# Edge-softmax pipeline: cap rows broadcast by DMA instead of through the PE, one-hot in one instruction, scans moved one turn later, LayerNorm Newton steps moved to ScalarE

A Trainium2 kernel in raw Bass, reviewed for correctness before it was run.

## The reference

~~~python
import numpy as np
import jax
import jax.numpy as jnp
def _softmax(x, axis=-1):
    return jax.nn.softmax(x, axis=axis)
def _gelu(x):
    return jax.nn.gelu(x, approximate=True)
def _silu(x):
    return jax.nn.silu(x)
def _sigmoid(x):
    return jax.nn.sigmoid(x)
def _layernorm(x, axis=-1, eps=1e-05):
    m = jnp.mean(x, axis=axis, keepdims=True)
    v = jnp.var(x, axis=axis, keepdims=True)
    return (x - m) / jnp.sqrt(v + eps)
def _scatter_add(tgt, idx, src, axis=0):
    return tgt.at[idx].add(src)
def _segment_sum(src, seg, n):
    return jax.ops.segment_sum(src, seg, n)
kernel_name = 'mk_gnn_preln_d1_gnn_r8_282afd'
def setup_inputs(seed: int=0):
    np.random.seed(seed)
    _w = jnp.asarray
    def _rec_inputs():
        import jax
        import jax.numpy as jnp
        _gk = jax.random.key(seed)
        x = -0.000202 + 1 * jax.random.normal(jax.random.fold_in(_gk, 1), (6250, 128), jnp.float32)
        _s = jax.random.randint(jax.random.fold_in(_gk, 2), (50000,), 0, 6250, jnp.int32)
        _d = jax.random.randint(jax.random.fold_in(_gk, 3), (50000,), 0, 6250, jnp.int32)
        _loop = jnp.arange(6250, dtype=jnp.int32)
        src = jnp.concatenate([_s, _d, _loop])
        dst = jnp.concatenate([_d, _s, _loop])
        _o = jnp.argsort(dst, stable=True)
        src = src[_o]
        dst = dst[_o]
        edge_attr_128 = -5.16925e-05 + 1.00005 * jax.random.normal(jax.random.fold_in(_gk, 11), (106250, 128), jnp.float32)
        return (x, src, dst, edge_attr_128)
    x, src, dst, edge_attr_128 = _rec_inputs()
    def _L0_gnn_setup():
        import jax, jax.numpy as jnp
        import numpy as np
        N, E, H = (6250, 100000, 128)
        EPS = 1e-07
        BN_EPS = 1e-05
        LN_EPS = 1e-05
        key = jax.random.key(seed)
        ks = jax.random.split(key, 12)
        return dict(h=jax.random.normal(ks[0], (N, H), jnp.float32), edge_index=jax.random.randint(ks[1], (2, E), 0, N, dtype=jnp.int32), edge_attr=jax.random.normal(ks[2], (E, H), jnp.float32), bn_weight=1.0 + 0.1 * jax.random.normal(ks[3], (H,), jnp.float32), bn_bias=0.1 * jax.random.normal(ks[4], (H,), jnp.float32), bn_mean=0.1 * jax.random.normal(ks[5], (H,), jnp.float32), bn_var=jax.random.uniform(ks[6], (H,), jnp.float32, 0.5, 1.5), t=jnp.array(1.0, jnp.float32), W1=jax.random.normal(ks[7], (H, 2 * H), jnp.float32) / np.float32(np.sqrt(H)), b1=jnp.zeros((2 * H,), jnp.float32), ln_weight=jnp.ones((2 * H,), jnp.float32), ln_bias=jnp.zeros((2 * H,), jnp.float32), W2=jax.random.normal(ks[8], (2 * H, H), jnp.float32) / np.float32(np.sqrt(2 * H)), b2=jnp.zeros((H,), jnp.float32))
    _L0_gnn_all = _L0_gnn_setup()
    _L0_gnn_in = {k: v for k, v in _L0_gnn_all.items() if k in ('bn_weight', 'bn_bias', 'bn_mean', 'bn_var', 't', 'W1', 'b1', 'ln_weight', 'ln_bias', 'W2', 'b2')}
    del _L0_gnn_all
    return {'x': x, 'src': src, 'dst': dst, 'edge_attr_128': edge_attr_128, 'L0_gnn_bn_weight': _L0_gnn_in['bn_weight'], 'L0_gnn_bn_bias': _L0_gnn_in['bn_bias'], 'L0_gnn_bn_mean': _L0_gnn_in['bn_mean'], 'L0_gnn_bn_var': _L0_gnn_in['bn_var'], 'L0_gnn_t': _L0_gnn_in['t'], 'L0_gnn_W1': _L0_gnn_in['W1'], 'L0_gnn_b1': _L0_gnn_in['b1'], 'L0_gnn_ln_weight': _L0_gnn_in['ln_weight'], 'L0_gnn_ln_bias': _L0_gnn_in['ln_bias'], 'L0_gnn_W2': _L0_gnn_in['W2'], 'L0_gnn_b2': _L0_gnn_in['b2']}
def reference(x, src, dst, edge_attr_128, L0_gnn_bn_weight, L0_gnn_bn_bias, L0_gnn_bn_mean, L0_gnn_bn_var, L0_gnn_t, L0_gnn_W1, L0_gnn_b1, L0_gnn_ln_weight, L0_gnn_ln_bias, L0_gnn_W2, L0_gnn_b2):
    import jax
    import jax.numpy as jnp
    def _L0_gnn_ref(h, edge_index, edge_attr, bn_weight, bn_bias, bn_mean, bn_var, t, W1, b1, ln_weight, ln_bias, W2, b2):
        import jax, jax.numpy as jnp
        import numpy as np
        N, E, H = (6250, 100000, 128)
        EPS = 1e-07
        BN_EPS = 1e-05
        LN_EPS = 1e-05
        x = h
        hn = (x - bn_mean) * jax.lax.rsqrt(bn_var + BN_EPS) * bn_weight + bn_bias
        hn = jax.nn.relu(hn)
        src, dst = (edge_index[0], edge_index[1])
        msg = jax.nn.relu(hn[src] + edge_attr) + EPS
        logits = msg * t
        seg_max = jax.ops.segment_max(jax.lax.stop_gradient(logits), dst, num_segments=N)
        seg_max = jnp.where(jnp.isfinite(seg_max), seg_max, 0.0)
        ex = jnp.exp(logits - seg_max[dst])
        denom = jax.ops.segment_sum(ex, dst, num_segments=N)
        alpha = ex / (denom[dst] + 1e-16)
        agg = jax.ops.segment_sum(msg * alpha, dst, num_segments=N)
        out = agg + hn
        y = out @ W1 + b1
        mu = y.mean(-1, keepdims=True)
        var = ((y - mu) ** 2).mean(-1, keepdims=True)
        y = (y - mu) * jax.lax.rsqrt(var + LN_EPS) * ln_weight + ln_bias
        y = jax.nn.relu(y)
        y = y @ W2 + b2
        return x + y
    edge_index = jnp.stack([src, dst])
    h = jnp.maximum(_layernorm(x, axis=-1), 0.0)
    x = x + _L0_gnn_ref(h, edge_index, edge_attr_128, L0_gnn_bn_weight, L0_gnn_bn_bias, L0_gnn_bn_mean, L0_gnn_bn_var, L0_gnn_t, L0_gnn_W1, L0_gnn_b1, L0_gnn_ln_weight, L0_gnn_ln_bias, L0_gnn_W2, L0_gnn_b2)
    return x
_drawn_inputs = setup_inputs
def setup_inputs(seed=0):
    import zlib
    import numpy as np
    out = dict(_drawn_inputs(seed))
    spreads = {'L0_gnn_b1': (0.0, 0.385),
     'L0_gnn_ln_weight': (1.0, 0.2),
     'L0_gnn_ln_bias': (0.0, 0.1),
     'L0_gnn_b2': (0.0, 0.1)}
    factors = {}
    for name, (base, spread) in spreads.items():
        noise = np.random.default_rng([zlib.crc32(name.encode()), seed]).standard_normal(out[name].shape)
        drawn = base * np.exp(spread * noise) if base else spread * noise
        out[name] = jnp.asarray(drawn.astype(out[name].dtype))
    for name, factor in factors.items():
        out[name] = (out[name] * factor).astype(out[name].dtype)
    return out
~~~

## The kernel before

This version passed the check below.

~~~python
import concourse.bass as bass
from concourse import mybir
from contextlib import ExitStack
FP32 = mybir.dt.float32
BF16 = mybir.dt.bfloat16
I32 = mybir.dt.int32
ALU = mybir.AluOpType
ACT = mybir.ActivationFunctionType
AX = mybir.AxisListType
P = 128
N = 6250
E = 106250
H = 128
H2 = 2 * H
T = 13
CE = T * P
K = -(-E // CE)
EP = K * CE
SLOTS = 6
CAPS = 3
DEPTH = 4
LOOPS = (K - SLOTS) // SLOTS
NB = 8
RB = EP // P // NB
NW = 6250 + P
BIG = 1.5e38
SMEPS = 1e-7
BNEPS = 1e-5
LNEPS = 1e-5
def build(nc, x, src, dst, ea, bn_w, bn_b, bn_m, bn_v, t_in, W1, b1, ln_w, ln_b, W2, b2, out):
    hn_dram = nc.dram_tensor("hn_rows", (N, H), FP32).ap()
    xh_dram = nc.dram_tensor("xh_rows", (N, H), FP32).ap()
    cap_dram = nc.dram_tensor("cap_row", (EP + 1,), BF16).ap()
    ctx = ExitStack()
    with ctx:
        def sb(name, shape, dt=FP32):
            return ctx.enter_context(nc.sbuf_tensor(name, shape, dt))
        def sem(name):
            return ctx.enter_context(nc.semaphore(name))
        ident = sb("ident", [P, P])
        iota = sb("iota", [P, P])
        ones_row = sb("ones_row", [1, P])
        ones_row16 = sb("ones_row16", [1, P], BF16)
        ones_col = sb("ones_col", [P, 1])
        bnp = sb("bnp", [P, 4, H])
        bnA = sb("bnA", [P, H])
        bnB = sb("bnB", [P, H])
        tcol = sb("tcol", [P, 1])
        w1s = sb("w1s", [P, H2])
        w2s = sb("w2s", [P, 2, H])
        b1s = sb("b1s", [1, H2])
        b2s = sb("b2s", [1, H])
        lncol = sb("lncol", [P, 2, 2])
        capw = sb("capw", [RB, NB, P], BF16)
        cap0w = sb("cap0w", [1, 1], BF16)
        srcT = sb("srcT", [P, K * T])
        dstT = sb("dstT", [P, K * T])
        dl = sb("dl", [P, K, T])
        nbf = sb("nbf", [P, K])
        nbi = sb("nbi", [1, K], I32)
        nbc = sb("nbc", [1, K], I32)
        bad = sb("bad", [P, 8])
        badi = sb("badi", [1, 1], I32)
        gidx = sb("gidx", [P, SLOTS, T], I32)
        S = sb("S", [P, SLOTS, T, H])
        capr = sb("capr", [1, CAPS, CE + 1], BF16)
        cap = sb("cap", [P, 2, CE + 1], BF16)
        zT = sb("zT", [P, 2, CE])
        MM = sb("MM", [P, 4, CE])
        Mf, Mb = MM[:, 0:2, :], MM[:, 2:4, :]
        ex = sb("ex", [P, 2, T, H])
        OH = sb("OH", [P, 2, T, P])
        def early(t, a):
            return t[0:RB, :, :, :].rearrange("r a j c -> r (a j c)")[:, 0:a * NB * P]
        idx_i = early(ex, 3).bitcast(I32).rearrange("r (a b p) -> r a b p", a=3, b=NB)
        idx_f = early(OH, 3).rearrange("r (a b p) -> r a b p", a=3, b=NB)
        cmp_f = early(ex, 1).rearrange("r (b p) -> r b p", b=NB)
        carry = sb("carry", [P, SLOTS, 2])
        fac = sb("fac", [P, SLOTS])
        tab = sb("tab", [P, 2, NW])
        xw = sb("xw", [P, 2, H])
        hw = sb("hw", [P, 2, H])
        oT = sb("oT", [P, 4, P])
        st = sb("st", [P, 6])
        xst = sb("xst", [P, T, 6])
        xmv = sb("xmv", [P, 4, T, 2])
        xrs = sb("xrs", [P, 4, T])
        xnm = sb("xnm", [P, 4, T])
        mv = sb("mv", [P, 8])
        mvi = sb("mvi", [P, 2], I32)
        yn = sb("yn", [P, H2])
        h2 = sb("h2", [P, 2, P])
        res = sb("res", [P, 2, H])
        def pb(name):
            return ctx.enter_context(nc.psum_tensor(name, [P, 512], FP32))
        ping = [pb("ping0"), pb("ping1")]
        MT = ctx.enter_context(nc.psum_tensor("MT", [P, 2048], FP32))
        DN = pb("DN")
        PM = pb("PM")
        s_turn_sp = sem("sync_waited")
        s_turn_gp = sem("gpsimd_waited")
        s_turn_dve = sem("vector_waited")
        s_idx = sem("idx_rows_loaded")
        s_bn = sem("bn_loaded")
        s_x = [sem(f"x_piece_loaded{q}") for q in range(4)]
        s_xvar = sem("x_variance_ready")
        s_xsd = sem("x_std_ready")
        s_xsc = sem("x_scale_ready")
        s_h = sem("h_piece_ready")
        s_xh = sem("x_plus_h_ready")
        s_xhp = [sem(f"x_plus_h_stored{q}") for q in range(4)]
        s_par = sem("mlp_params_loaded")
        s_win = sem("window_steps")
        s_capw = sem("cap_row_stored")
        s_const = sem("constants_ready")
        s_dve = sem("dve_steps")
        s_act = sem("act_steps")
        s_std = sem("bn_std_ready")
        s_ab = sem("bn_affine_ready")
        s_abT = sem("bn_affine_transposed")
        s_abc = sem("bn_columns_ready")
        s_aff = sem("hn_affine_done")
        s_hn = sem("hn_piece_ready")
        s_hnp = sem("hn_stored")
        s_if = sem("idx_float_ready")
        s_capc = sem("cap_rows_ready")
        s_iT = sem("idx_transposed")
        s_iTc = sem("idx_transposes_copied")
        s_nbp = sem("window_bases_broadcast")
        s_nb = sem("window_bases_ready")
        s_ea = [sem(f"edge_attr_loaded{q}") for q in range(SLOTS)]
        s_tail = sem("edge_attr_tail_loaded")
        s_capr = [sem(f"cap_loaded{q}") for q in range(CAPS)]
        s_gi = sem("gather_idx_ready")
        s_g = [sem(f"gathered{q}") for q in range(SLOTS)]
        s_relu = sem("relu_done")
        s_unit = sem("psum_unit_ready")
        s_evac = sem("psum_unit_evacuated")
        s_fwd = sem("forward_max_done")
        s_scan = sem("scans_done")
        s_cm = sem("carry_min_done")
        s_gap = sem("carry_gap_ready")
        s_mT = sem("max_transposed")
        s_d = sem("logit_gap_ready")
        s_fac = sem("carry_factor_ready")
        s_exp = sem("exp_done")
        s_p = sem("weighted_msg_ready")
        s_sum = sem("sums_ready")
        s_mrg = sem("chunk_merged")
        s_tab0 = sem("tables_cleared")
        s_xw = [sem(f"window_loaded{q}") for q in range(2)]
        s_bad = sem("general_path_flag_ready")
        s_xT = sem("x_window_transposed")
        s_hT = sem("hn_window_ready")
        s_o = sem("mlp_input_ready")
        s_y = sem("hidden_ready")
        s_var = sem("ln_stats_ready")
        s_sd = sem("ln_std_ready")
        s_nrm = sem("ln_scale_ready")
        s_yn = sem("hidden_normalised")
        s_yT = sem("hidden_transposed")
        s_h2 = sem("hidden_activated")
        s_o2 = sem("mlp_output_ready")
        s_res = sem("result_ready")
        s_out = sem("result_stored")
        XQ, XJ = 4, N // P // 4
        XT = N - XQ * XJ * P
        tiles = [XJ, XJ, XJ, XJ + 1]
        xq = [S[:, q, 0:tiles[q], :] for q in range(XQ)]
        hbuf = (Mf[:, 0, :], Mf[:, 1, :], Mb[:, 0, :], Mb[:, 1, :])
        hq = [hbuf[q][:, 0:tiles[q] * H].rearrange("p (j c) -> p j c", c=H) for q in range(XQ)]
        def piece(rows, q):
            return rows[0:XQ * XJ * P, :].rearrange("(p q j) c -> q p j c", p=P, q=XQ)[q]
        class Chunk:
            def __init__(self, i, u):
                self.i, self.u = i + u // SLOTS, u % SLOTS
                self.k = self.i * SLOTS + self.u
                self.slot, self.par = self.u, self.u % 2
                self.peeled = isinstance(i, int)
            def back(self, n):
                return Chunk(self.i, self.u - n)
            def exists(self):
                return not self.peeled or 0 <= self.k < K
            def rounds(self, m):
                return self.i * (SLOTS // m) + self.u // m + 1
        def turns(eng, body, loops=LOOPS):
            for u in range(SLOTS):
                body(Chunk(0, u))
            with eng.Fori(1, loops + 1) as i:
                for u in range(SLOTS):
                    body(Chunk(i, u))
            for k in range((loops + 1) * SLOTS, K + DEPTH):
                body(Chunk(k // SLOTS, k % SLOTS))
        def wait_count(eng, s, n):
            if not isinstance(n, int) or n > 0:
                eng.wait_ge(s, n)
        flat = "p a b -> p (a b)"
        tiles_flat = "p j c -> p (j c)"
        dn = DN[:, 0:2 * P].rearrange("p (a n) -> p a n", a=2)
        def of(t, k):
            return t[0:1, k:k + 1] if isinstance(k, int) else t[0:1, bass.ds(k, 1)]
        block = ctx.enter_context(nc.Block())
        @block.sync
        def _(sp):
            for q in range(XQ):
                sp.dma_start(xq[q][:, 0:XJ, :], piece(x, q)).then_inc(s_x[q], 16)
            sp.dma_start(xq[XQ - 1][0:XT, XJ, :], x[N - XT:N, :]).then_inc(s_x[XQ - 1], 16)
            sp.dma_start(xq[XQ - 1][XT:P, XJ, :], x[0:P - XT, :]).then_inc(s_x[XQ - 1], 16)
            for q, v in enumerate((bn_w, bn_b, bn_m, bn_v)):
                sp.dma_start(bnp[:, q, :], v.rearrange("(a n) -> a n", a=1).to_broadcast([P, H])).then_inc(s_bn, 16)
            FULL = (NB - 1) * RB * P
            last_rows = (E - FULL) // P
            sp.wait_ge(s_const, 1)
            for a, (arr, o) in enumerate(((src, 0), (dst, 0), (dst, 1))):
                sp.dma_start(idx_i[:, a, 0:NB - 1, :],
                             arr[o:o + FULL].rearrange("(b r p) -> r b p", b=NB - 1, r=RB)).then_inc(s_idx, 16)
                sp.dma_start(idx_i[0:last_rows, a, NB - 1, :],
                             arr[FULL + o:FULL + o + last_rows * P].rearrange("(r p) -> r p", p=P)).then_inc(s_idx, 16)
                rest = E - FULL - last_rows * P - o
                sp.dma_start(idx_i[last_rows:last_rows + 1, a, NB - 1, 0:rest],
                             arr[E - rest:E].rearrange("(a n) -> a n", a=1)).then_inc(s_idx, 16)
            with nc.allow_non_contiguous_dma(reason="small parameter columns"):
                sp.dma_start(tcol[:, :], t_in.rearrange("(a n) -> a n", a=1).to_broadcast([P, 1])).then_inc(s_par, 16)
                sp.dma_start(lncol[:, 0, :], ln_w.rearrange("(h c) -> c h", c=H)).then_inc(s_par, 16)
                sp.dma_start(lncol[:, 1, :], ln_b.rearrange("(h c) -> c h", c=H)).then_inc(s_par, 16)
            sp.dma_start(w1s[:, :], W1).then_inc(s_par, 16)
            sp.dma_start(w2s[:, :, :], W2.rearrange("(h p) n -> p h n", p=P)).then_inc(s_par, 16)
            sp.dma_start(b1s[:, :], b1.rearrange("(a n) -> a n", a=1)).then_inc(s_par, 16)
            sp.dma_start(b2s[:, :], b2.rearrange("(a n) -> a n", a=1)).then_inc(s_par, 16)
            sp.wait_ge(s_capc, 1)
            for b in range(NB):
                sp.dma_start(cap_dram[1 + b * RB * P:1 + (b + 1) * RB * P].rearrange("(r p) -> r p", p=P),
                             capw[:, b, :]).then_inc(s_capw, 16)
            sp.dma_start(cap_dram[0:1].rearrange("(a n) -> a n", a=1), cap0w[:, :]).then_inc(s_capw, 16)
            def load_edges(c):
                if c.peeled and c.k == K - 1:
                    base = c.k * CE
                    full = (E - base) // P
                    rest = E - base - full * P
                    sp.dma_start(S[:, c.slot, 0:full, :],
                                 ea[base:base + full * P, :].rearrange("(j p) c -> p j c", p=P)).then_inc(s_tail, 16)
                    sp.dma_start(S[0:rest, c.slot, full, :], ea[E - rest:E, :]).then_inc(s_tail, 16)
                    sp.dma_start(S[rest:P, c.slot, full, :], ea[0:P - rest, :]).then_inc(s_tail, 16)
                    for j in range(full + 1, T):
                        sp.dma_start(S[:, c.slot, j, :], ea[0:P, :]).then_inc(s_tail, 16)
                else:
                    sp.dma_start(S[:, c.slot, :, :],
                                 ea[bass.ds(c.k * CE, CE), :].rearrange("(j p) c -> p j c", p=P)).then_inc(s_ea[c.slot], 16)
            def load_cap(c):
                sp.dma_start(capr[0:1, c.u % CAPS, :],
                             cap_dram[bass.ds(c.k * CE, CE + 1)].rearrange("(a n) -> a n", a=1)).then_inc(s_capr[c.u % CAPS], 16)
            for q in range(XQ):
                sp.wait_ge(s_xh, q + 1)
                sp.dma_start(piece(xh_dram, q), xq[q][:, 0:XJ, :]).then_inc(s_xhp[q], 16)
                if q == XQ - 1:
                    sp.dma_start(xh_dram[N - XT:N, :], xq[q][0:XT, XJ, :]).then_inc(s_xhp[q], 16)
                sp.wait_ge(s_hn, q + 1)
                sp.dma_start(piece(hn_dram, q), hq[q][:, 0:XJ, :]).then_inc(s_hnp, 16)
                if q == XQ - 1:
                    sp.dma_start(hn_dram[N - XT:N, :], hq[q][0:XT, XJ, :]).then_inc(s_hnp, 16)
                sp.wait_ge(s_xhp[q], 16 if q < XQ - 1 else 32)
                load_edges(Chunk(0, q))
            for u in range(XQ, SLOTS):
                load_edges(Chunk(0, u))
            sp.wait_ge(s_capw, 16 * (NB + 1))
            load_cap(Chunk(0, 0))
            load_cap(Chunk(0, 1))
            sp.wait_ge(s_hnp, 16 * (XQ + 1))
            sp.wait_ge(s_nb, 1)
            def wait(s, n):
                if not isinstance(n, int) or n > 0:
                    sp.wait_ge(s, n)
                    sp.sem_inc(s_turn_sp, 1)
            def turn(c):
                w = c.back(4)
                if w.exists():
                    store_window(w.k, w.par, sp.value_load(of(nbc, w.k), min_val=0, max_val=N - P))
                w = c.back(2)
                if w.exists():
                    wait(s_res, w.k - 1)
                    load_window(w.par, sp.value_load(of(nbc, w.k), min_val=0, max_val=N - P))
                n = c.back(-2)
                if n.exists():
                    wait(s_evac, 8 * (n.k - 2))
                    load_cap(n)
                n = c.back(2 - SLOTS)
                if n.exists() and not (n.peeled and n.k < SLOTS):
                    wait(s_sum, n.k - SLOTS + 1)
                    load_edges(n)
            def load_window(par, base):
                sp.dma_start(xw[:, par, :], xh_dram[bass.ds(base, P), :]).then_inc(s_xw[par], 16)
                sp.dma_start(hw[:, par, :], hn_dram[bass.ds(base, P), :]).then_inc(s_xw[par], 16)
            def store_window(w, par, base):
                wait(s_out, 16 * w)
                wait(s_res, w + 1)
                sp.dma_start(out[bass.ds(base, P), :], res[:, par, :]).then_inc(s_out, 16)
            turns(sp, turn, LOOPS - 1)
            sp.wait_ge(s_out, 16 * K)
        @block.gpsimd
        def _(gp):
            gp.memset(idx_i[:, 0, NB - 1, :], 0)
            gp.memset(idx_i[:, 1:3, NB - 1, :], N).then_inc(s_const, 1)
            gp.memset(ident[:, :], 0.0).then_inc(s_const, 1)
            gp.wait_ge(s_const, 2)
            gp.affine_select(out=ident[:, :], in_=ident[:, :], compare_op=ALU.not_equal, fill=1.0, base=0,
                             pattern=[[-1, P]], channel_multiplier=1).then_inc(s_const, 1)
            gp.iota(iota[:, :], [[1, P]], base=0, channel_multiplier=0,
                    allow_small_or_imprecise_dtypes=True).then_inc(s_const, 1)
            gp.memset(ones_row[:, :], 1.0)
            gp.memset(ones_row16[:, :], 1.0)
            gp.memset(cap0w[:, :], -BIG)
            gp.memset(ones_col[:, :], 1.0).then_inc(s_const, 1)
            gp.memset(tab[:, :, :], 0.0).then_inc(s_tab0, 1)
            for q in range(XQ):
                gp.wait_ge(s_h, q + 1)
                gp.tensor_tensor(xq[q], xq[q], hq[q], ALU.add).then_inc(s_xh, 1)
            gp.wait_ge(s_hnp, 16 * (XQ + 1))
            def turn(c):
                if not c.exists():
                    return
                gp.wait_ge(s_gi, c.k + 1)
                if c.peeled and c.k == K - 1:
                    gp.wait_ge(s_tail, 16 * (3 + T - 1 - (E - c.k * CE) // P))
                else:
                    gp.wait_ge(s_ea[c.slot], 16 * c.rounds(SLOTS))
                gp.sem_inc(s_turn_gp, 1)
                for j in range(T):
                    gp.indirect_dma_start(S[:, c.slot, j, :], None, hn_dram[:, :],
                                          bass.IndirectOffsetOnAxis(ap=gidx[:, c.slot, j:j + 1], axis=0),
                                          compute_op=ALU.add).then_inc(s_g[c.slot], 16)
            turns(gp, turn)
        @block.scalar
        def _(act):
            act.wait_ge(s_std, 1)
            act.activation(bnp[:, 3, :], bnp[:, 3, :], ACT.Sqrt).then_inc(s_std, 1)
            def normalise(q):
                act.wait_ge(s_xvar, q + 1)
                act.activation(xrs[:, q, 0:tiles[q]], xmv[:, q, 0:tiles[q], 1], ACT.Sqrt).then_inc(s_xsd, 1)
                act.wait_ge(s_xsc, q + 1)
                for j in range(tiles[q]):
                    ins = act.activation(hq[q][:, j, :], xq[q][:, j, :], ACT.Relu,
                                         bias=xnm[:, q, j:j + 1], scale=xrs[:, q, j:j + 1])
                ins.then_inc(s_h, 1)
            def relu_hn(q):
                act.wait_ge(s_aff, q + 1)
                act.activation(hq[q], hq[q], ACT.Relu).then_inc(s_hn, 1)
            normalise(0)
            for q in range(1, XQ):
                normalise(q)
                relu_hn(q - 1)
            relu_hn(XQ - 1)
            act.wait_ge(s_iTc, 2)
            def indices(c):
                act.activation(gidx[:, c.slot, :], srcT[:, bass.ds(c.k * T, T)], ACT.Copy).then_inc(s_gi, 1)
            for u in range(SLOTS):
                indices(Chunk(0, u))
            act.wait_ge(s_par, 16 * 7)
            def stage1(c):
                act.wait_ge(s_g[c.slot], 16 * T * c.rounds(SLOTS))
                act.activation(S[:, c.slot, :, :], S[:, c.slot, :, :], ACT.Relu).then_inc(s_relu, 1)
                if c.back(-SLOTS).exists():
                    indices(c.back(-SLOTS))
                wait_count(act, s_gap, c.k - 1)
                for u in range(8):
                    g = u // 2
                    act.wait_ge(s_unit, c.k * 8 + u + 1)
                    if u % 2 == 0:
                        n = min(512, CE + 1 - 512 * g)
                        act.activation(cap[:, c.par, 512 * g:512 * g + n], ping[0][:, 0:n], ACT.Copy).then_inc(s_evac, 1)
                    else:
                        n = min(512, CE - 512 * g)
                        act.activation(zT[:, c.par, 512 * g:512 * g + n], ping[1][:, 0:n], ACT.Copy,
                                       scale=tcol[:, 0:1]).then_inc(s_evac, 1)
            def stage2(c):
                act.wait_ge(s_gap, c.k + 1)
                act.activation(fac[:, c.slot:c.slot + 1], carry[:, c.slot, 1:2], ACT.Exp).then_inc(s_fac, 1)
                act.wait_ge(s_d, c.k + 1)
                act.activation(ex[:, c.par, :, :], ex[:, c.par, :, :], ACT.Exp).then_inc(s_exp, 1)
            def hidden_normalise(w):
                act.wait_ge(s_nrm, w + 1)
                act.activation(yn[:, :], PM[:, 0:H2], ACT.Identity, bias=mv[:, 4:5], scale=mv[:, 3:4]).then_inc(s_yn, 1)
            def hidden_activate(w):
                act.wait_ge(s_yT, w + 1)
                for h in range(2):
                    ins = act.activation(h2[:, h, :], PM[:, 256 + 128 * h:384 + 128 * h], ACT.Relu,
                                         bias=lncol[:, 1, h:h + 1], scale=lncol[:, 0, h:h + 1])
                ins.then_inc(s_h2, 1)
            def turn(c):
                if c.back(4).exists():
                    hidden_activate(c.back(4).k)
                if c.exists():
                    stage1(c)
                if c.back(1).exists():
                    stage2(c.back(1))
                if c.back(3).exists():
                    hidden_normalise(c.back(3).k)
            turns(act, turn, LOOPS - 1)
        @block.vector
        def _(v):
            count = [0]
            def link(ins):
                count[0] += 1
                ins.then_inc(s_dve, 1)
                v.wait_ge(s_dve, count[0])
            v.wait_ge(s_bn, 64)
            v.tensor_scalar(bnp[:, 3, :], bnp[:, 3, :], BNEPS, None, ALU.add).then_inc(s_std, 1)
            def stats(q):
                v.wait_ge(s_x[q], 16 if q < XQ - 1 else 48)
                for j in range(tiles[q]):
                    ins = v.bn_stats(xst[:, j, :], xq[q][:, j, :])
                link(ins)
                for j in range(tiles[q]):
                    ins = v.bn_aggr(xmv[:, q, j, :], xst[:, j, :])
                link(ins)
                n = tiles[q]
                v.tensor_scalar(xmv[:, q, 0:n, 1], xmv[:, q, 0:n, 1], LNEPS, None, ALU.add).then_inc(s_xvar, 1)
                v.wait_ge(s_xsd, q + 1)
                link(v.reciprocal(xrs[:, q, 0:n], xrs[:, q, 0:n]))
                v.scalar_tensor_tensor(xnm[:, q, 0:n], xmv[:, q, 0:n, 0], -1.0, xrs[:, q, 0:n], ALU.mult, ALU.mult).then_inc(s_xsc, 1)
            def affine(q):
                v.wait_ge(s_xh, q + 1)
                bA = bnA[:, :].rearrange("p (a c) -> p a c", a=1).to_broadcast([P, tiles[q], H])
                bB = bnB[:, :].rearrange("p (a c) -> p a c", a=1).to_broadcast([P, tiles[q], H])
                link(v.tensor_tensor(hq[q], hq[q], bA, ALU.mult))
                v.tensor_tensor(hq[q], hq[q], bB, ALU.add).then_inc(s_aff, 1)
            stats(0)
            v.wait_ge(s_std, 2)
            link(v.reciprocal(bnp[:, 3, :], bnp[:, 3, :]))
            link(v.tensor_tensor(bnA[:, :], bnp[:, 3, :], bnp[:, 0, :], ALU.mult))
            link(v.tensor_tensor(bnB[:, :], bnp[:, 2, :], bnA[:, :], ALU.mult))
            link(v.tensor_tensor(bnB[:, :], bnp[:, 1, :], bnB[:, :], ALU.subtract))
            stats(1)
            v.wait_ge(s_idx, 16 * 9)
            v.tensor_copy(idx_f, idx_i).then_inc(s_if, 1)
            v.wait_ge(s_if, 1)
            affine(0)
            link(v.tensor_tensor(cmp_f, idx_f[:, 2, :, :], idx_f[:, 1, :, :], ALU.is_equal))
            v.tensor_scalar(capw[:, :, :], cmp_f, 0.5, 2 * BIG, ALU.subtract, ALU.mult).then_inc(s_capc, 1)
            stats(2)
            affine(1)
            v.wait_ge(s_iT, 1)
            for a, column in enumerate((srcT, dstT)):
                for b in range(2):
                    o = 1024 * a + 512 * b
                    v.tensor_copy(column[:, b * 4 * RB:(b + 1) * 4 * RB], MT[:, o:o + 4 * RB]).then_inc(s_iTc, 1)
            stats(3)
            affine(2)
            affine(3)
            v.wait_ge(s_nbp, 1)
            link(v.tensor_copy(nbf[:, :], PM[:, 0:K]))
            v.tensor_copy(nbi[:, :], nbf[0:1, :])
            v.tensor_scalar(nbc[:, :], nbf[0:1, :], float(N - P), None, ALU.min)
            v.wait_ge(s_iTc, 4)
            v.tensor_tensor(dl[:, :, :], dstT[:, :].rearrange("p (k j) -> p k j", j=T),
                            nbf[:, :].rearrange("p (k a) -> p k a", a=1).to_broadcast([P, K, T]),
                            ALU.subtract).then_inc(s_nb, 1)
            v.wait_ge(s_nb, 1)
            v.wait_ge(s_par, 16 * 7)
            v.wait_ge(s_hnp, 16 * (XQ + 1))
            v.wait_ge(s_tab0, 1)
            link(v.memset(Mf[:, 1, CE - 1:CE], -BIG))
            def gap_onehot(c):
                v.wait_ge(s_mT, c.k + 1)
                wait_count(v, s_sum, c.k - 1)
                v.scalar_tensor_tensor(ex[:, c.par, :, :].rearrange(tiles_flat), S[:, c.slot, :, :].rearrange(tiles_flat),
                                       tcol[:, 0:1], MT[:, 0:CE], ALU.mult, ALU.subtract).then_inc(s_d, 1)
                for j in range(T):
                    v.tensor_scalar(OH[:, c.par, j, :], iota[:, :], dl[:, c.k, j:j + 1] if c.peeled else dl[:, bass.ds(c.k, 1), j],
                                    None, ALU.is_equal)
            def scans(c):
                v.wait_ge(s_evac, (c.k + 1) * 8)
                before = Mf[:, 1 - c.par, CE - 1:CE]
                v.tensor_tensor_scan(Mf[:, c.par, :], cap[:, c.par, 0:CE], zT[:, c.par, :],
                                     before, ALU.min, ALU.max).then_inc(s_fwd, 1)
                v.tensor_tensor(carry[:, c.slot, 0:1], before, cap[:, c.par, 0:1], ALU.min).then_inc(s_cm, 1)
                v.wait_ge(s_fwd, c.k + 1)
                v.tensor_tensor_scan(Mb[:, c.par, ::-1], cap[:, c.par, 1:CE + 1][:, ::-1], Mf[:, c.par, ::-1],
                                     -BIG, ALU.min, ALU.max).then_inc(s_scan, 1)
                v.wait_ge(s_scan, c.k + 1)
                v.wait_ge(s_cm, c.k + 1)
                v.tensor_tensor(carry[:, c.slot, 1:2], carry[:, c.slot, 0:1], Mb[:, c.par, 0:1], ALU.subtract).then_inc(s_gap, 1)
            def weight(c):
                v.wait_ge(s_exp, c.k + 1)
                v.tensor_tensor(S[:, c.slot, :, :], S[:, c.slot, :, :], ex[:, c.par, :, :], ALU.mult).then_inc(s_p, 1)
            def merge(c):
                v.wait_ge(s_sum, c.k + 1)
                v.wait_ge(s_fac, c.k + 1)
                nb = v.value_load(of(nbi, c.k), min_val=0, max_val=N)
                wait_count(v, s_mrg, c.k)
                v.scalar_tensor_tensor(tab[:, :, bass.ds(nb, 1)], tab[:, :, bass.ds(nb, 1)], fac[:, c.slot:c.slot + 1],
                                       dn[:, :, 0:1], ALU.mult, ALU.add)
                v.tensor_copy(tab[:, :, bass.ds(nb + 1, P - 1)], dn[:, :, 1:P]).then_inc(s_mrg, 1)
            STEPS = 18
            def window_linker(w, start):
                n = [start]
                def wlink(ins):
                    n[0] += 1
                    ins.then_inc(s_win, 1)
                    v.wait_ge(s_win, w * STEPS + n[0])
                    v.sem_inc(s_turn_dve, 1)
                return wlink
            def aggregate(w, base):
                wlink = window_linker(w, 0)
                D = tab[:, 0, bass.ds(base, P)]
                v.wait_ge(s_mrg, w + 1)
                wlink(v.tensor_scalar(oT[:, 0, :], D, 1e-16, None, ALU.add))
                wlink(v.reciprocal(oT[:, 1, :], oT[:, 0, :]))
                wlink(v.scalar_tensor_tensor(oT[:, 2, :], D, SMEPS, tab[:, 1, bass.ds(base, P)], ALU.mult, ALU.add))
                wlink(v.tensor_tensor(oT[:, 2, :], oT[:, 2, :], oT[:, 1, :], ALU.mult))
                v.wait_ge(s_xT, w + 1)
                v.tensor_tensor(oT[:, 3, :], oT[:, 2, :], PM[:, 0:P], ALU.add).then_inc(s_o, 1)
            def hidden_stats(w):
                wlink = window_linker(w, 4)
                v.wait_ge(s_y, w + 1)
                var, y, ha = mv[:, 2:3], mv[:, 3:4], mv[:, 5:6]
                wlink(v.bn_stats(st[:, :], PM[:, 0:H2]))
                wlink(v.bn_aggr(mv[:, 0:2], st[:, :]))
                wlink(v.tensor_scalar(var, mv[:, 1:2], LNEPS, None, ALU.add))
                wlink(v.tensor_scalar(mvi[:, 0:1], var.bitcast(I32), 1, None, ALU.logical_shift_right))
                wlink(v.tensor_scalar(y.bitcast(I32), mvi[:, 0:1], -1.0, float(0x5f3759df), ALU.mult, ALU.add))
                for _ in range(3):
                    wlink(v.scalar_tensor_tensor(ha, y, var, y, ALU.mult, ALU.mult))
                    wlink(v.tensor_scalar(ha, ha, -0.5, 1.5, ALU.mult, ALU.add))
                    wlink(v.tensor_tensor(y, y, ha, ALU.mult))
                v.scalar_tensor_tensor(mv[:, 4:5], mv[:, 0:1], -1.0, y, ALU.mult, ALU.mult).then_inc(s_nrm, 1)
            def finish(w, par):
                v.wait_ge(s_o2, w + 1)
                wait_count(v, s_out, 16 * (w - 1))
                v.tensor_tensor(res[:, par, :], xw[:, par, :], PM[:, 0:H], ALU.add).then_inc(s_res, 1)
            def turn(c):
                if c.back(1).exists():
                    gap_onehot(c.back(1))
                w = c.back(4)
                if w.exists():
                    finish(w.k, w.par)
                w = c.back(3)
                if w.exists():
                    aggregate(w.k, v.value_load(of(nbc, w.k), min_val=0, max_val=N - P))
                if c.exists():
                    scans(c)
                if w.exists():
                    hidden_stats(w.k)
                if c.back(1).exists():
                    weight(c.back(1))
                if c.back(2).exists():
                    merge(c.back(2))
            turns(v, turn)
        @block.tensor
        def _(pe):
            pe.wait_ge(s_const, 5)
            pe.wait_ge(s_if, 1)
            for a in range(2):
                for b in range(NB):
                    o = 1024 * a + 512 * (b // 4) + RB * (b % 4)
                    ins = pe.transpose(MT[:, o:o + RB], idx_f[:, a, b, :], ident[0:RB, 0:RB])
            ins.then_inc(s_iT, 1)
            pe.wait_ge(s_iTc, 4)
            pe.matmul(PM[:, 0:K], ones_row[0:1, :], dstT[0:1, 0:K * T:T], start=True, stop=True).then_inc(s_nbp, 1)
            pe.wait_ge(s_nb, 1)
            def transposes(c):
                pe.wait_ge(s_capr[c.u % CAPS], 16 * c.rounds(CAPS))
                for u in range(8):
                    g = u // 2
                    wait_count(pe, s_evac, c.k * 8 + u - 1)
                    if u % 2 == 0:
                        n = min(512, CE + 1 - 512 * g)
                        pe.matmul(ping[0][:, 0:n], ones_row16[0:1, :], capr[0:1, c.u % CAPS, 512 * g:512 * g + n],
                                  start=True, stop=True).then_inc(s_unit, 1)
                    else:
                        if u == 1:
                            pe.wait_ge(s_relu, c.k + 1)
                        for j in range(4 * g, min(4 * g + 4, T)):
                            ins = pe.transpose(ping[1][:, (j - 4 * g) * P:(j - 4 * g + 1) * P], S[:, c.slot, j, :], ident[:, :])
                        ins.then_inc(s_unit, 1)
            def max_transposes(c):
                pe.wait_ge(s_scan, c.k + 1)
                wait_count(pe, s_d, c.k)
                for j in range(T):
                    ins = pe.transpose(MT[:, j * P:(j + 1) * P], Mb[:, c.par, j * P:(j + 1) * P], ident[:, :])
                ins.then_inc(s_mT, 1)
            def sums(c):
                pe.wait_ge(s_p, c.k + 1)
                wait_count(pe, s_mrg, c.k)
                for j in range(T):
                    pe.matmul(DN[:, 0:P], ex[:, c.par, j, :], OH[:, c.par, j, :], start=(j == 0), stop=(j == T - 1),
                              skip_group_check=True)
                    ins = pe.matmul(DN[:, P:2 * P], S[:, c.slot, j, :], OH[:, c.par, j, :], start=False, stop=(j == T - 1),
                                    skip_group_check=True)
                ins.then_inc(s_sum, 1)
            def hn_transpose(w, par, loads):
                pe.wait_ge(s_xw[par], 32 * loads)
                wait_count(pe, s_res, w)
                pe.transpose(PM[:, 0:P], hw[:, par, :], ident[:, :]).then_inc(s_xT, 1)
            def hidden(w):
                pe.wait_ge(s_o, w + 1)
                pe.matmul(PM[:, 0:H2], oT[:, 3, :], w1s[:, :], start=True, stop=False)
                pe.matmul(PM[:, 0:H2], ones_row[0:1, :], b1s[0:1, :], start=False, stop=True).then_inc(s_y, 1)
            def hidden_transpose(w):
                pe.wait_ge(s_yn, w + 1)
                pe.transpose(PM[:, 256:384], yn[:, 0:H], ident[:, :])
                pe.transpose(PM[:, 384:512], yn[:, H:H2], ident[:, :]).then_inc(s_yT, 1)
            def project(w):
                pe.wait_ge(s_h2, w + 1)
                pe.matmul(PM[:, 0:H], h2[:, 0, :], w2s[:, 0, :], start=True, stop=False)
                pe.matmul(PM[:, 0:H], h2[:, 1, :], w2s[:, 1, :], start=False, stop=False)
                pe.matmul(PM[:, 0:H], ones_row[0:1, :], b2s[0:1, :], start=False, stop=True).then_inc(s_o2, 1)
            def turn(c):
                if c.exists():
                    transposes(c)
                if c.back(4).exists():
                    project(c.back(4).k)
                w = c.back(3)
                if w.exists():
                    hn_transpose(w.k, w.par, w.rounds(2))
                if c.back(2).exists():
                    sums(c.back(2))
                if w.exists():
                    hidden(w.k)
                if c.exists():
                    max_transposes(c)
                if w.exists():
                    hidden_transpose(w.k)
            turns(pe, turn)
_INS = ['x', 'src', 'dst', 'edge_attr_128', 'L0_gnn_bn_weight', 'L0_gnn_bn_bias', 'L0_gnn_bn_mean', 'L0_gnn_bn_var',
        'L0_gnn_t', 'L0_gnn_W1', 'L0_gnn_b1', 'L0_gnn_ln_weight', 'L0_gnn_ln_bias', 'L0_gnn_W2', 'L0_gnn_b2']
def kernel(**inputs):
    import numpy as np
    import concourse.bacc as bacc
    from concourse.bass_utils import run_bass_kernel_spmd
    nc = bacc.Bacc("TRN2", target_bir_lowering=False, num_devices=1)
    arrays, args = {}, []
    for name in _INS:
        a = np.ascontiguousarray(inputs[name])
        arrays[f"in_{name}"] = a
        args.append(nc.dram_tensor(f"in_{name}", a.shape, mybir.dt.from_np(a.dtype), kind="ExternalInput").ap())
    args.append(nc.dram_tensor("out_rows", (N, H), FP32, kind="ExternalOutput").ap())
    build(nc, *args)
    r = run_bass_kernel_spmd(nc, [arrays], core_ids=[0])
    return r.results[0]["out_rows"]
~~~

## The change

The change takes work off TensorE, ScalarE and VectorE in the per-chunk turn. The cap row is broadcast to 128 partitions directly by DMA into three rotating buffers, so the `ping` banks carry only message transposes, four groups per chunk. The 13 one-hot instructions become one broadcast compare. The Newton refinement of the LayerNorm reciprocal square root moves to ScalarE, and the turn orders of VectorE and TensorE are rearranged so that scans and max transposes run one turn after the transposes.

~~~diff
--- before.py
+++ after.py
@@ -17,8 +17,9 @@
 K = -(-E // CE)
 EP = K * CE
 SLOTS = 6
 CAPS = 3
+GROUPS = -(-T // 4)
 DEPTH = 4
 LOOPS = (K - SLOTS) // SLOTS
 NB = 8
 RB = EP // P // NB
@@ -39,10 +40,9 @@
             return ctx.enter_context(nc.semaphore(name))
         ident = sb("ident", [P, P])
         iota = sb("iota", [P, P])
         ones_row = sb("ones_row", [1, P])
-        ones_row16 = sb("ones_row16", [1, P], BF16)
-        ones_col = sb("ones_col", [P, 1])
+        c15 = sb("c15", [P, 1])
         bnp = sb("bnp", [P, 4, H])
         bnA = sb("bnA", [P, H])
         bnB = sb("bnB", [P, H])
         tcol = sb("tcol", [P, 1])
@@ -62,10 +62,9 @@
         bad = sb("bad", [P, 8])
         badi = sb("badi", [1, 1], I32)
         gidx = sb("gidx", [P, SLOTS, T], I32)
         S = sb("S", [P, SLOTS, T, H])
-        capr = sb("capr", [1, CAPS, CE + 1], BF16)
-        cap = sb("cap", [P, 2, CE + 1], BF16)
+        cap = sb("cap", [P, CAPS, CE + 1], BF16)
         zT = sb("zT", [P, 2, CE])
         MM = sb("MM", [P, 4, CE])
         Mf, Mb = MM[:, 0:2, :], MM[:, 2:4, :]
         ex = sb("ex", [P, 2, T, H])
@@ -87,8 +86,9 @@
         xrs = sb("xrs", [P, 4, T])
         xnm = sb("xnm", [P, 4, T])
         mv = sb("mv", [P, 8])
         mvi = sb("mvi", [P, 2], I32)
+        nr = sb("nr", [P, 4])
         yn = sb("yn", [P, H2])
         h2 = sb("h2", [P, 2, P])
         res = sb("res", [P, 2, H])
         def pb(name):
@@ -154,10 +154,10 @@
         s_hT = sem("hn_window_ready")
         s_o = sem("mlp_input_ready")
         s_y = sem("hidden_ready")
         s_var = sem("ln_stats_ready")
-        s_sd = sem("ln_std_ready")
-        s_nrm = sem("ln_scale_ready")
+        s_ve = sem("ln_var_shifted")
+        s_nt = sem("newton_steps")
         s_yn = sem("hidden_normalised")
         s_yT = sem("hidden_transposed")
         s_h2 = sem("hidden_activated")
         s_o2 = sem("mlp_output_ready")
@@ -246,10 +246,11 @@
                 else:
                     sp.dma_start(S[:, c.slot, :, :],
                                  ea[bass.ds(c.k * CE, CE), :].rearrange("(j p) c -> p j c", p=P)).then_inc(s_ea[c.slot], 16)
             def load_cap(c):
-                sp.dma_start(capr[0:1, c.u % CAPS, :],
-                             cap_dram[bass.ds(c.k * CE, CE + 1)].rearrange("(a n) -> a n", a=1)).then_inc(s_capr[c.u % CAPS], 16)
+                b = c.u % CAPS
+                sp.dma_start(cap[:, b, :], cap_dram[bass.ds(c.k * CE, CE + 1)].rearrange("(a n) -> a n", a=1)
+                             .to_broadcast([P, CE + 1])).then_inc(s_capr[b], 16)
             for q in range(XQ):
                 sp.wait_ge(s_xh, q + 1)
                 sp.dma_start(piece(xh_dram, q), xq[q][:, 0:XJ, :]).then_inc(s_xhp[q], 16)
                 if q == XQ - 1:
@@ -263,9 +264,8 @@
             for u in range(XQ, SLOTS):
                 load_edges(Chunk(0, u))
             sp.wait_ge(s_capw, 16 * (NB + 1))
             load_cap(Chunk(0, 0))
-            load_cap(Chunk(0, 1))
             sp.wait_ge(s_hnp, 16 * (XQ + 1))
             sp.wait_ge(s_nb, 1)
             def wait(s, n):
                 if not isinstance(n, int) or n > 0:
@@ -278,11 +278,11 @@
                 w = c.back(2)
                 if w.exists():
                     wait(s_res, w.k - 1)
                     load_window(w.par, sp.value_load(of(nbc, w.k), min_val=0, max_val=N - P))
-                n = c.back(-2)
+                n = c.back(-1)
                 if n.exists():
-                    wait(s_evac, 8 * (n.k - 2))
+                    wait(s_gap, n.k - CAPS + 1)
                     load_cap(n)
                 n = c.back(2 - SLOTS)
                 if n.exists() and not (n.peeled and n.k < SLOTS):
                     wait(s_sum, n.k - SLOTS + 1)
@@ -306,11 +306,10 @@
                              pattern=[[-1, P]], channel_multiplier=1).then_inc(s_const, 1)
             gp.iota(iota[:, :], [[1, P]], base=0, channel_multiplier=0,
                     allow_small_or_imprecise_dtypes=True).then_inc(s_const, 1)
             gp.memset(ones_row[:, :], 1.0)
-            gp.memset(ones_row16[:, :], 1.0)
             gp.memset(cap0w[:, :], -BIG)
-            gp.memset(ones_col[:, :], 1.0).then_inc(s_const, 1)
+            gp.memset(c15[:, :], 1.5).then_inc(s_const, 1)
             gp.memset(tab[:, :, :], 0.0).then_inc(s_tab0, 1)
             for q in range(XQ):
                 gp.wait_ge(s_h, q + 1)
                 gp.tensor_tensor(xq[q], xq[q], hq[q], ALU.add).then_inc(s_xh, 1)
@@ -360,26 +359,34 @@
                 act.activation(S[:, c.slot, :, :], S[:, c.slot, :, :], ACT.Relu).then_inc(s_relu, 1)
                 if c.back(-SLOTS).exists():
                     indices(c.back(-SLOTS))
                 wait_count(act, s_gap, c.k - 1)
-                for u in range(8):
-                    g = u // 2
-                    act.wait_ge(s_unit, c.k * 8 + u + 1)
-                    if u % 2 == 0:
-                        n = min(512, CE + 1 - 512 * g)
-                        act.activation(cap[:, c.par, 512 * g:512 * g + n], ping[0][:, 0:n], ACT.Copy).then_inc(s_evac, 1)
-                    else:
-                        n = min(512, CE - 512 * g)
-                        act.activation(zT[:, c.par, 512 * g:512 * g + n], ping[1][:, 0:n], ACT.Copy,
-                                       scale=tcol[:, 0:1]).then_inc(s_evac, 1)
+                for g in range(GROUPS):
+                    n = min(512, CE - 512 * g)
+                    act.wait_ge(s_unit, c.k * GROUPS + g + 1)
+                    act.activation(zT[:, c.par, 512 * g:512 * g + n], ping[g % 2][:, 0:n], ACT.Copy,
+                                   scale=tcol[:, 0:1]).then_inc(s_evac, 1)
             def stage2(c):
                 act.wait_ge(s_gap, c.k + 1)
                 act.activation(fac[:, c.slot:c.slot + 1], carry[:, c.slot, 1:2], ACT.Exp).then_inc(s_fac, 1)
                 act.wait_ge(s_d, c.k + 1)
                 act.activation(ex[:, c.par, :, :], ex[:, c.par, :, :], ACT.Exp).then_inc(s_exp, 1)
+            NEWTON = 10
             def hidden_normalise(w):
-                act.wait_ge(s_nrm, w + 1)
-                act.activation(yn[:, :], PM[:, 0:H2], ACT.Identity, bias=mv[:, 4:5], scale=mv[:, 3:4]).then_inc(s_yn, 1)
+                n = [0]
+                def nlink(ins):
+                    n[0] += 1
+                    ins.then_inc(s_nt, 1)
+                    act.wait_ge(s_nt, w * NEWTON + n[0])
+                act.wait_ge(s_var, w + 1)
+                y = mv[:, 3:4]
+                for _ in range(3):
+                    nlink(act.activation(nr[:, 0:1], y, ACT.Square))
+                    nlink(act.activation(nr[:, 1:2], nr[:, 0:1], ACT.Identity, bias=c15[:, 0:1], scale=mv[:, 5:6]))
+                    nlink(act.activation(nr[:, 2:3], y, ACT.Copy, scale=nr[:, 1:2]))
+                    y = nr[:, 2:3]
+                nlink(act.activation(nr[:, 3:4], y, ACT.Copy, scale=mv[:, 6:7]))
+                act.activation(yn[:, :], PM[:, 0:H2], ACT.Identity, bias=nr[:, 3:4], scale=y).then_inc(s_yn, 1)
             def hidden_activate(w):
                 act.wait_ge(s_yT, w + 1)
                 for h in range(2):
                     ins = act.activation(h2[:, h, :], PM[:, 256 + 128 * h:384 + 128 * h], ACT.Relu,
@@ -458,24 +465,28 @@
             v.wait_ge(s_par, 16 * 7)
             v.wait_ge(s_hnp, 16 * (XQ + 1))
             v.wait_ge(s_tab0, 1)
             link(v.memset(Mf[:, 1, CE - 1:CE], -BIG))
-            def gap_onehot(c):
+            def gap(c):
                 v.wait_ge(s_mT, c.k + 1)
                 wait_count(v, s_sum, c.k - 1)
                 v.scalar_tensor_tensor(ex[:, c.par, :, :].rearrange(tiles_flat), S[:, c.slot, :, :].rearrange(tiles_flat),
                                        tcol[:, 0:1], MT[:, 0:CE], ALU.mult, ALU.subtract).then_inc(s_d, 1)
-                for j in range(T):
-                    v.tensor_scalar(OH[:, c.par, j, :], iota[:, :], dl[:, c.k, j:j + 1] if c.peeled else dl[:, bass.ds(c.k, 1), j],
-                                    None, ALU.is_equal)
+            def onehot(c):
+                wait_count(v, s_sum, c.k - 1)
+                d = dl[:, c.k, :] if c.peeled else dl[:, bass.ds(c.k, 1), :].rearrange("p a j -> p (a j)")
+                v.tensor_tensor(OH[:, c.par, :, :], iota[:, :].rearrange("p (a n) -> p a n", a=1).to_broadcast([P, T, P]),
+                                d.rearrange("p (j a) -> p j a", a=1).to_broadcast([P, T, P]), ALU.is_equal)
             def scans(c):
-                v.wait_ge(s_evac, (c.k + 1) * 8)
+                v.wait_ge(s_capr[c.u % CAPS], 16 * c.rounds(CAPS))
+                v.wait_ge(s_evac, (c.k + 1) * GROUPS)
+                caps = cap[:, c.u % CAPS, :]
                 before = Mf[:, 1 - c.par, CE - 1:CE]
-                v.tensor_tensor_scan(Mf[:, c.par, :], cap[:, c.par, 0:CE], zT[:, c.par, :],
+                v.tensor_tensor_scan(Mf[:, c.par, :], caps[:, 0:CE], zT[:, c.par, :],
                                      before, ALU.min, ALU.max).then_inc(s_fwd, 1)
-                v.tensor_tensor(carry[:, c.slot, 0:1], before, cap[:, c.par, 0:1], ALU.min).then_inc(s_cm, 1)
+                v.tensor_tensor(carry[:, c.slot, 0:1], before, caps[:, 0:1], ALU.min).then_inc(s_cm, 1)
                 v.wait_ge(s_fwd, c.k + 1)
-                v.tensor_tensor_scan(Mb[:, c.par, ::-1], cap[:, c.par, 1:CE + 1][:, ::-1], Mf[:, c.par, ::-1],
+                v.tensor_tensor_scan(Mb[:, c.par, ::-1], caps[:, 1:CE + 1][:, ::-1], Mf[:, c.par, ::-1],
                                      -BIG, ALU.min, ALU.max).then_inc(s_scan, 1)
                 v.wait_ge(s_scan, c.k + 1)
                 v.wait_ge(s_cm, c.k + 1)
                 v.tensor_tensor(carry[:, c.slot, 1:2], carry[:, c.slot, 0:1], Mb[:, c.par, 0:1], ALU.subtract).then_inc(s_gap, 1)
@@ -489,9 +500,9 @@
                 wait_count(v, s_mrg, c.k)
                 v.scalar_tensor_tensor(tab[:, :, bass.ds(nb, 1)], tab[:, :, bass.ds(nb, 1)], fac[:, c.slot:c.slot + 1],
                                        dn[:, :, 0:1], ALU.mult, ALU.add)
                 v.tensor_copy(tab[:, :, bass.ds(nb + 1, P - 1)], dn[:, :, 1:P]).then_inc(s_mrg, 1)
-            STEPS = 18
+            STEPS = 7
             def window_linker(w, start):
                 n = [start]
                 def wlink(ins):
                     n[0] += 1
@@ -511,38 +522,37 @@
                 v.tensor_tensor(oT[:, 3, :], oT[:, 2, :], PM[:, 0:P], ALU.add).then_inc(s_o, 1)
             def hidden_stats(w):
                 wlink = window_linker(w, 4)
                 v.wait_ge(s_y, w + 1)
-                var, y, ha = mv[:, 2:3], mv[:, 3:4], mv[:, 5:6]
                 wlink(v.bn_stats(st[:, :], PM[:, 0:H2]))
                 wlink(v.bn_aggr(mv[:, 0:2], st[:, :]))
-                wlink(v.tensor_scalar(var, mv[:, 1:2], LNEPS, None, ALU.add))
-                wlink(v.tensor_scalar(mvi[:, 0:1], var.bitcast(I32), 1, None, ALU.logical_shift_right))
-                wlink(v.tensor_scalar(y.bitcast(I32), mvi[:, 0:1], -1.0, float(0x5f3759df), ALU.mult, ALU.add))
-                for _ in range(3):
-                    wlink(v.scalar_tensor_tensor(ha, y, var, y, ALU.mult, ALU.mult))
-                    wlink(v.tensor_scalar(ha, ha, -0.5, 1.5, ALU.mult, ALU.add))
-                    wlink(v.tensor_tensor(y, y, ha, ALU.mult))
-                v.scalar_tensor_tensor(mv[:, 4:5], mv[:, 0:1], -1.0, y, ALU.mult, ALU.mult).then_inc(s_nrm, 1)
+                v.tensor_scalar(mv[:, 6:7], mv[:, 0:1], -1.0, None, ALU.mult)
+                wlink(v.tensor_scalar(mv[:, 2:3], mv[:, 1:2], LNEPS, None, ALU.add))
+                v.tensor_scalar(mv[:, 5:6], mv[:, 2:3], -0.5, None, ALU.mult)
+                v.tensor_scalar(mvi[:, 0:1], mv[:, 2:3].bitcast(I32), 1, None, ALU.logical_shift_right).then_inc(s_ve, 1)
+                v.wait_ge(s_ve, w + 1)
+                v.tensor_scalar(mv[:, 3:4].bitcast(I32), mvi[:, 0:1], -1.0, float(0x5f3759df), ALU.mult, ALU.add).then_inc(s_var, 1)
             def finish(w, par):
                 v.wait_ge(s_o2, w + 1)
                 wait_count(v, s_out, 16 * (w - 1))
                 v.tensor_tensor(res[:, par, :], xw[:, par, :], PM[:, 0:H], ALU.add).then_inc(s_res, 1)
             def turn(c):
-                if c.back(1).exists():
-                    gap_onehot(c.back(1))
+                b = c.back(1)
+                if b.exists():
+                    scans(b)
                 w = c.back(4)
                 if w.exists():
                     finish(w.k, w.par)
                 w = c.back(3)
                 if w.exists():
                     aggregate(w.k, v.value_load(of(nbc, w.k), min_val=0, max_val=N - P))
-                if c.exists():
-                    scans(c)
+                if b.exists():
+                    gap(b)
+                    onehot(b)
                 if w.exists():
                     hidden_stats(w.k)
-                if c.back(1).exists():
-                    weight(c.back(1))
+                if b.exists():
+                    weight(b)
                 if c.back(2).exists():
                     merge(c.back(2))
             turns(v, turn)
         @block.tensor
@@ -557,22 +567,14 @@
             pe.wait_ge(s_iTc, 4)
             pe.matmul(PM[:, 0:K], ones_row[0:1, :], dstT[0:1, 0:K * T:T], start=True, stop=True).then_inc(s_nbp, 1)
             pe.wait_ge(s_nb, 1)
             def transposes(c):
-                pe.wait_ge(s_capr[c.u % CAPS], 16 * c.rounds(CAPS))
-                for u in range(8):
-                    g = u // 2
-                    wait_count(pe, s_evac, c.k * 8 + u - 1)
-                    if u % 2 == 0:
-                        n = min(512, CE + 1 - 512 * g)
-                        pe.matmul(ping[0][:, 0:n], ones_row16[0:1, :], capr[0:1, c.u % CAPS, 512 * g:512 * g + n],
-                                  start=True, stop=True).then_inc(s_unit, 1)
-                    else:
-                        if u == 1:
-                            pe.wait_ge(s_relu, c.k + 1)
-                        for j in range(4 * g, min(4 * g + 4, T)):
-                            ins = pe.transpose(ping[1][:, (j - 4 * g) * P:(j - 4 * g + 1) * P], S[:, c.slot, j, :], ident[:, :])
-                        ins.then_inc(s_unit, 1)
+                pe.wait_ge(s_relu, c.k + 1)
+                for g in range(GROUPS):
+                    wait_count(pe, s_evac, c.k * GROUPS + g - 1)
+                    for j in range(4 * g, min(4 * g + 4, T)):
+                        ins = pe.transpose(ping[g % 2][:, (j - 4 * g) * P:(j - 4 * g + 1) * P], S[:, c.slot, j, :], ident[:, :])
+                    ins.then_inc(s_unit, 1)
             def max_transposes(c):
                 pe.wait_ge(s_scan, c.k + 1)
                 wait_count(pe, s_d, c.k)
                 for j in range(T):
@@ -604,21 +606,21 @@
                 pe.matmul(PM[:, 0:H], h2[:, 0, :], w2s[:, 0, :], start=True, stop=False)
                 pe.matmul(PM[:, 0:H], h2[:, 1, :], w2s[:, 1, :], start=False, stop=False)
                 pe.matmul(PM[:, 0:H], ones_row[0:1, :], b2s[0:1, :], start=False, stop=True).then_inc(s_o2, 1)
             def turn(c):
+                if c.back(4).exists():
+                    project(c.back(4).k)
                 if c.exists():
                     transposes(c)
-                if c.back(4).exists():
-                    project(c.back(4).k)
                 w = c.back(3)
                 if w.exists():
                     hn_transpose(w.k, w.par, w.rounds(2))
+                if c.back(1).exists():
+                    max_transposes(c.back(1))
+                if w.exists():
+                    hidden(w.k)
                 if c.back(2).exists():
                     sums(c.back(2))
-                if w.exists():
-                    hidden(w.k)
-                if c.exists():
-                    max_transposes(c)
                 if w.exists():
                     hidden_transpose(w.k)
             turns(pe, turn)
 _INS = ['x', 'src', 'dst', 'edge_attr_128', 'L0_gnn_bn_weight', 'L0_gnn_bn_bias', 'L0_gnn_bn_mean', 'L0_gnn_bn_var',
~~~

## The check

The check is the build for the chip, then a run in the instruction-level simulator with its race detector on. The run must end, and the outputs must be finite and agree with the reference within bounds. The ways it can end:

A. it passes
B. a data race: two accesses to the same memory (SBUF, PSUM or DRAM) that nothing orders, a PSUM bank conflict among them
C. a semaphore race: a wait that different increments can meet, or an increment or clear that is not ordered with a wait and can change what the wait sees
D. deadlock or hang: instructions wait on each other for ever, whether the build finds the cycle, the simulator stops, or the run times out
E. NaN or inf turns up in an output or on the way
F. wrong values: finite, but they differ from the reference by more than the check allows
G. a read of memory that was never written or still holds another tile's data, or an access out of bounds
H. the build refuses the kernel: no space, an operand or instruction that the hardware rules do not allow, or a check of the builder such as low-precision accumulation
I. the chip stops the program with an error

## The review, before the run

Constants: K = 64, T = 13, CE = 1664, GROUPS = 4, CAPS = 3, LOOPS = 9.

**Cap buffers.** The SP queue writes `cap[:, b, :]` and only `scans` reads it.
- Turn c loads chunk c+1 after `wait(s_gap, n.k - CAPS + 1)`, that is `s_gap >= c-1`, so chunk c-2, the slot's last user, is finished. Its gap instruction follows the waits on `s_scan` and `s_cm`, so all three reads of the slot are covered.
- Chunk 0 is preloaded and turns 0 to 62 load 1 to 63, each once.
- The last load reads elements 104832 to 106496, exactly EP + 1.
- The wait `16 * c.rounds(CAPS)` matches because 6 is a multiple of 3. Only one load per semaphore is in flight, so no foreign increment can meet it.

**Ping banks.** Unit m = 4k+g uses `ping[g % 2]`. PE waits `s_evac >= m-1`, so unit m-2 is evacuated. ACT waits `k*GROUPS+g+1`, and `scans` waits `(k+1)*GROUPS`. The last group is 128 columns and one transpose.

**zT, Mf, Mb, MT.**
- ACT rewrites `zT[par]` after `s_gap >= k-1`, so scans k-2 are done.
- `Mb[par]` is rewritten two chunks later, after `gap` waited on `s_mT`.
- MT is rewritten only after `s_d >= k`.

**ex and OH.** Both `gap` and `onehot` wait `s_sum >= k-1`, so sums k-2 are done with the same parity. OH has no increment of its own, but `weight` follows it on VectorE and PE waits on `s_p`, as before.

**PM and DN.** PM passes in turn through `s_xT`, `s_o`, `s_y`, `s_var`, `s_yn`, `s_yT`, `s_h2`, `s_o2`, `s_res`. The new PE order keeps that chain. DN is guarded by `s_sum` and `s_mrg`. No two engines meet in one bank.

**Newton on ACT.**
- Three rounds of three plus one make 10 `nlink` calls, equal to `NEWTON`.
- VectorE links four steps in `aggregate` and three in `hidden_stats`, equal to `STEPS = 7`. The shift result has its own wait on `s_ve`.
- `mv[:, 5:6]` and `mv[:, 6:7]` carry no increment, but the later `s_var` instruction on the same FIFO covers them, the pattern `merge` already uses.
- Window w+1 overwrites `mv` only after `s_y`. PE issues that after `hidden_transpose(w)` waited on `s_yn`, so ACT has finished reading.
- `c15` is the fifth `s_const` increment. PE waits for five, and ACT inherits this through `s_iT` and `s_iTc`.

**Deadlock.** In turn c, VectorE's `scans(c-1)` needs cap c-1 from SP turn c-2 and evacuations from ACT turn c-1. `aggregate(c-3)` needs `hn_transpose`, which needs `finish(c-4)`, placed earlier on VectorE, and a window loaded in SP turn c-1. `gap(c-1)` needs `max_transposes(c-1)`, which stands before `hidden(c-3)` on PE and needs `scans` and, through `s_d`, the `gap` of the previous turn. `project(c-4)` now leads the PE turn; its `s_h2` comes from the head of ACT's turn. No cycle. The drain to turn 67 finishes window 63.

**Numerics.** `nr[:, 1:2]` is 1.5 - 0.5·var·y², y is multiplied by it, and the bias is -mean·y. Three rounds from the bit-trick seed reach fp32 accuracy. The ACT formula `func(scale * in + bias)` (the Trainium skill, "ScalarE: Activation LUTs") makes `Copy` with a pointer scale a product. The existing zT evacuation uses that form, but its scale is t = 1.0, so it proved little.

**Build.** Removing `capr` more than pays for the third cap buffer. The bf16 slot at byte 3330 is element-aligned, which suffices (the Trainium skill, "SBUF — State Buffer"). No use of `ones_row16`, `ones_col`, `s_sd` or `s_nrm` remains.

**Least trust.** `to_broadcast` is now applied to register-offset slices, in `load_cap` and in `onehot`'s `d`. Before, it was applied only to static patterns; register-offset slices with `rearrange` already worked. The ten consecutive ACT waits on `s_nt` with register values come next, since VectorE's `wlink` adds a `sem_inc` that `nlink` lacks. The inner waits of `scans` also go without one.

A 0.82, B 0.05, C 0.02, D 0.02, E 0.01, F 0.04, G 0.01, H 0.03, I 0.00

Forecast: A

## The result

The version passed the check.

## Why

The run shows that every wait was met, that the race detector raised nothing and that the values agreed. The places below carry most of the risk; the slips named are worked out from the code and were not run.

**Cap buffers.** Turn c loads chunk c+1 after `wait(s_gap, n.k - CAPS + 1)`, that is `s_gap >= c-1`. Chunk c-2, the last user of that slot, has then completed its gap instruction, which stands behind `v.wait_ge(s_scan, c.k + 1)` and `v.wait_ge(s_cm, c.k + 1)`. With `n.k - CAPS` the wait would be one chunk short, and in turn 2 the broadcast DMA could overwrite a cap row not yet fully scanned. From turn 4 on, `store_window` in the same SP turn waits for `s_res` from a `finish` that follows `scans(c-1)` on VectorE, which also covers it. The consumer's wait `16 * c.rounds(CAPS)` is exact, because a slot's next load starts only after the earlier one was waited for and used.

**Group counts.** PE increments `s_unit` and ACT increments `s_evac` four times a chunk. All their waits now use `GROUPS`: `c.k * GROUPS + g + 1`, `c.k * GROUPS + g - 1` and `(c.k + 1) * GROUPS`. A leftover 8 in `scans` would wait for 8 evacuations when chunk 0 gives 4. Chunk 1 could supply the rest, but the scans of chunk 1 would then wait for 16, and ACT would stop at 12, in `stage2` of chunk 1, which waits for the `s_gap` that those scans post.

**Newton steps.** Three rounds of three `nlink` calls and one more make 10, equal to `NEWTON`. VectorE links four steps in `aggregate` and three in `hidden_stats`, equal to `STEPS = 7`. Had `STEPS` stayed at 18, window 0 would pass and window 1 would wait for 19 with only 8 increments made.

**Reuse of `mv` and `nr`.** The next window's `bn_stats` waits for `s_y`. PE issues that `hidden` after `hidden_transpose`, which waited on `s_yn`, so ACT has finished with the old statistics.

**Turn order.** On PE, `max_transposes` stands before `hidden` and `hidden_transpose`. On VectorE, `gap` stands before `hidden_stats`. If `max_transposes` stood after `hidden_transpose`, PE would wait on `s_yn`. ACT would produce it only after `s_var`, and VectorE would produce `s_var` only after `gap`, which waits on `s_mT` from that same `max_transposes`. That is a cycle.

**One-hot.** `wait_count(v, s_sum, c.k - 1)` protects `OH[par]` from the sums two chunks back. PE reads the new one-hot after `s_p`, whose instruction `weight` follows on VectorE.

**Numerics.** `Copy` with a pointer scale must multiply. If the scale were ignored, `nr[:, 3:4]` would be `y` instead of minus the mean times `y`, and the refinement would do nothing. The earlier kernel could not show this, as its scale is t = 1.0. This pass makes it close to certain for the simulator.

**Not settled.** The pass does not show which waits are tight or how large the margin in the values is. Nor does it explain why `wlink` carries a `sem_inc` that `nlink` does without. No run with a part left out is shown.

## On a chip

A simulator pass does not show whether the new order is faster or correct under a chip's timing, and no chip run is shown. One known hazard is covered in the code: the Trainium skill, "VectorE: DVE Perf Modes", reports stale same-engine reads of per-partition scalars when no semaphore stands between the instructions, a ScalarE accumulator output used as the next `scale` operand included. `nlink` puts a wait after each Newton step.

## The review in hindsight

The forecast was right. What decided it was counting with real numbers: the cap wait worked out to `s_gap >= c-1`, 10 links against `NEWTON`, and seven against `STEPS = 7`. The deadlock paragraph then placed `max_transposes(c-1)` before `hidden(c-3)` on PE.

It was also right to say that the old `Copy` with a scale of 1.0 "proved little". It left that open instead of treating the earlier pass as proof.

Two steps were looser than they read. The review says "register-offset slices with `rearrange` already worked". In the earlier kernel all such slices are DRAM sources of DMAs (`ea` and `cap_dram`). The operand `d` in `onehot` is an SBUF slice read by VectorE, where the earlier kernel used `dl[:, bass.ds(c.k, 1), j]` with no `rearrange`. The precedent was narrower than stated, though the place was rightly listed as least trusted.

The deadlock paragraph also left out that `transposes(c)` stands before `hn_transpose` on PE and needs `s_relu`, hence the gather of chunk c. That edge adds no cycle: SP issues the edge load for chunk c in turn c-4 (before the turns for the first six chunks), and ACT writes its indices six chunks ahead.

## What to carry to other kernels

When the number of steps per trip changes, recompute every cumulative wait that multiplies by it, and check the second trip, since a wrong factor can pass the first. When a consumer moves to another engine or a later turn, recompute the slot-reuse wait from that consumer's last read, and walk each engine's new order for cycles. An earlier pass is no evidence that an operand is applied when its value was neutral there, such as a scale of 1.0.
